# Wider load granularity for x: a 12-slot ring with eight-batch loads, four-batch stores, four-deep pick buffers and a short tail round

A Trainium2 kernel in raw Bass, reviewed for correctness before it was run.

## The reference

~~~python
import numpy as np
import jax
import jax.numpy as jnp
def _softmax(x, axis=-1):
    return jax.nn.softmax(x, axis=axis)
def _gelu(x):
    return jax.nn.gelu(x, approximate=True)
def _silu(x):
    return jax.nn.silu(x)
def _sigmoid(x):
    return jax.nn.sigmoid(x)
def _layernorm(x, axis=-1, eps=1e-05):
    m = jnp.mean(x, axis=axis, keepdims=True)
    v = jnp.var(x, axis=axis, keepdims=True)
    return (x - m) / jnp.sqrt(v + eps)
def _scatter_add(tgt, idx, src, axis=0):
    return tgt.at[idx].add(src)
def _segment_sum(src, seg, n):
    return jax.ops.segment_sum(src, seg, n)
kernel_name = 'mk_cond_resid_d2_seqx_r2_c5e634'
def setup_inputs(seed: int=0):
    np.random.seed(seed)
    _w = jnp.asarray
    def _rec_inputs():
        import jax
        import jax.numpy as jnp
        _rk = jax.random.key(seed)
        x = -7.109e-05 + 0.9999 * jax.random.normal(jax.random.fold_in(_rk, 1), (128, 128, 1024), jnp.float32)
        _lenS = 128 - jax.random.randint(jax.random.fold_in(_rk, 7), (128,), 0, max(1, 128 // 4) + 1, jnp.int32)
        _lenS2 = 128 - jax.random.randint(jax.random.fold_in(_rk, 8), (128,), 0, max(1, 128 // 4) + 1, jnp.int32)
        itok_B_1_198 = jax.random.randint(jax.random.fold_in(_rk, 11), (128,), 1, 199, jnp.int32)
        itok_B_0_7 = jax.random.randint(jax.random.fold_in(_rk, 12), (128,), 0, 8, jnp.int32)
        fside_8xS_0 = -0.00162727 + 0.0609077 * jax.random.normal(jax.random.fold_in(_rk, 13), (8, 128), jnp.float32)
        return (x, itok_B_1_198, itok_B_0_7, fside_8xS_0)
    x, itok_B_1_198, itok_B_0_7, fside_8xS_0 = _rec_inputs()
    def _L0_cond_setup():
        import jax, jax.numpy as jnp
        import numpy as np
        B, C, T = (128, 128, 1024)
        S, D = (200, 128)
        key = jax.random.key(seed)
        k1, k2, k3 = jax.random.split(key, 3)
        x = jax.random.normal(k1, (B, C, T), dtype=jnp.float32)
        conditions = jax.random.randint(k2, (B,), 0, S, dtype=jnp.int64)
        weights = jax.random.normal(k3, (S, C, D), dtype=jnp.float32) / jnp.sqrt(jnp.float32(C))
        return {'x': x, 'conditions': conditions, 'weights': weights}
    _L0_cond_all = _L0_cond_setup()
    _L0_cond_in = {k: v for k, v in _L0_cond_all.items() if k in ('weights',)}
    del _L0_cond_all
    def _L1_cond_setup():
        import jax, jax.numpy as jnp
        import numpy as np
        B, C, T = (64, 128, 1024)
        D, N = (128, 8)
        key = jax.random.key(seed)
        k_x, k_s, k_w, k_b = jax.random.split(key, 4)
        scale = 1.0 / np.sqrt(C)
        x = jax.random.normal(k_x, (B, C, T), dtype=jnp.float32)
        subjects = jax.random.randint(k_s, (B,), 0, N, dtype=jnp.int64)
        weights = jax.random.normal(k_w, (N, C, D), dtype=jnp.float32) * scale
        bias = jax.random.normal(k_b, (N, D), dtype=jnp.float32) * scale
        return {'x': x, 'subjects': subjects, 'weights': weights, 'bias': bias}
    _L1_cond_all = _L1_cond_setup()
    _L1_cond_in = {k: v for k, v in _L1_cond_all.items() if k in ('weights',)}
    del _L1_cond_all
    return {'x': x, 'itok_B_1_198': itok_B_1_198, 'itok_B_0_7': itok_B_0_7, 'fside_8xS_0': fside_8xS_0, 'L0_cond_weights': _L0_cond_in['weights'], 'L1_cond_weights': _L1_cond_in['weights']}
def reference(x, itok_B_1_198, itok_B_0_7, fside_8xS_0, L0_cond_weights, L1_cond_weights):
    import jax
    import jax.numpy as jnp
    def _L0_cond_ref(x, conditions, weights):
        import jax, jax.numpy as jnp
        import numpy as np
        B, C, T = (128, 128, 1024)
        S, D = (200, 128)
        w = weights[conditions]
        return jnp.einsum('bct,bcd->bdt', x, w)
    def _L1_cond_ref(x, subjects, weights, bias):
        import jax, jax.numpy as jnp
        import numpy as np
        B, C, T = (64, 128, 1024)
        D, N = (128, 8)
        w = weights[subjects]
        b = bias[subjects]
        out = jnp.einsum('bct,bcd->bdt', x, w)
        out = out + b[:, :, None]
        return out
    x = x + _L0_cond_ref(x, itok_B_1_198, L0_cond_weights)
    x = x + _L1_cond_ref(x, itok_B_0_7, L1_cond_weights, fside_8xS_0)
    return x
_drawn_inputs = setup_inputs
def setup_inputs(seed=0):
    import zlib
    import numpy as np
    out = dict(_drawn_inputs(seed))
    spreads = {}
    factors = {}
    for name, (base, spread) in spreads.items():
        noise = np.random.default_rng([zlib.crc32(name.encode()), seed]).standard_normal(out[name].shape)
        drawn = base * np.exp(spread * noise) if base else spread * noise
        out[name] = jnp.asarray(drawn.astype(out[name].dtype))
    for name, factor in factors.items():
        out[name] = (out[name] * factor).astype(out[name].dtype)
    return out
~~~

## The kernel before

This version passed the check below.

~~~python
from contextlib import ExitStack
import concourse.bass as bass
from concourse import mybir
F32 = mybir.dt.float32
I32 = mybir.dt.int32
ALU = mybir.AluOpType
ACT = mybir.ActivationFunctionType
def conditioned_residual_kernel(nc, x, cond, w0_t, w1_bias, out):
    NQ, C, QB, T = x.shape
    B = NQ * QB
    N0, _, D = w0_t.shape
    N1 = w1_bias.shape[1]
    assert C == D == 128
    PAIR = 2
    RING = 8
    QUAD = QB // PAIR
    QUADS = RING // QUAD
    PAIRS = B // PAIR
    ROUNDS = PAIRS // RING
    LAST = RING - 1
    ROUND_B = RING * PAIR
    HALF = T // 2
    MB = 2
    YB = 2
    AHEAD = QUADS - 1
    BY_PAIR = 2
    assert QUADS == 4 and QUAD == 2 and PAIRS % RING == 0 and HALF <= 512 and RING % MB == 0 and ROUND_B % YB == 0
    with ExitStack() as ctx:
        def sb(name, shape, dt=F32):
            return ctx.enter_context(nc.sbuf_tensor(name, shape, dt))
        def sem(name):
            return ctx.enter_context(nc.semaphore(name))
        xy = sb("xy", [C, RING, PAIR, T])
        w0_home = sb("w0_home", [C, B, D])
        w0_pick = sb("w0_pick", [C, RING, PAIR, D])
        j_all = sb("j_all", [C, N1, D + 1])
        j_pick = sb("j_pick", [C, RING, PAIR, D + 1])
        m_sb = sb("m_sb", [C, RING, PAIR, D])
        eye = sb("eye", [C, D])
        load_words = sb("load_words", [1, B, 2], I32)
        cond_words = sb("cond_words", [1, 2, B], I32)
        pick_words = sb("pick_words", [1, B, 2], I32)
        cond0_row = sb("cond0_row", [1, B])
        cond0_col = sb("cond0_col", [B, 1])
        ones = sb("ones", [1, B])
        batch_less_b = sb("batch_less_b", [B, B])
        same = sb("same", [B, B])
        same_batch = sb("same_batch", [B, B])
        home_less_b = sb("home_less_b", [B, 1])
        y_ps = ctx.enter_context(nc.psum_tensor("y_ps", [D, YB, 2, HALF], F32))
        m_ps = ctx.enter_context(nc.psum_tensor("m_ps", [C, MB, 512], F32))
        home_ps = ctx.enter_context(nc.psum_tensor("home_ps", [1, 512], F32))
        cond0_ps = ctx.enter_context(nc.psum_tensor("cond0_ps", [B, 512], F32))
        cond_loaded = sem("cond_loaded")
        ones_ready = sem("ones_ready")
        cond0_row_ready = sem("cond0_row_ready")
        cond0_spread = sem("cond0_spread")
        batch_counted = sem("batch_counted")
        home_step = sem("home_step")
        home_turned = sem("home_turned")
        home_ready = sem("home_ready")
        w1_loaded = sem("w1_loaded")
        pair_loaded = [sem(f"pair_loaded{s}") for s in range(QUAD)]
        x_loaded = [sem(f"x_loaded{q}") for q in range(QUADS)]
        w0_loaded = [sem(f"w0_loaded{s}") for s in range(RING)]
        stored = [sem(f"stored{q}") for q in range(QUADS)]
        last_x_loaded = [sem(f"last_x_loaded{n}") for n in range(2 * PAIR)]
        last_stored = sem("last_stored")
        eye_cleared = sem("eye_cleared")
        eye_ready = sem("eye_ready")
        j_ready = sem("j_ready")
        picked = sem("picked")
        product_ready = sem("product_ready")
        m_ready = [sem(f"m_ready{s}") for s in range(MB)]
        y_ready = sem("y_ready")
        left_out = [sem(f"left_out{s}") for s in range(YB)]
        right_out = [sem(f"right_out{s}") for s in range(YB)]
        def half(h):
            return slice(h * HALF, (h + 1) * HALF)
        def slots(q):
            return xy[:, q * QUAD:(q + 1) * QUAD, :, :].rearrange("c s k t -> c (s k t)")
        def quad_of(t, r, q):
            return t[bass.ds(r * QUADS + q, 1), :, :, :].rearrange("n c k t -> (n c) (k t)")
        def pair_of(t, n, s):
            return t[n, :, (s % QUAD) * PAIR:(s % QUAD + 1) * PAIR, :].rearrange("c k t -> c (k t)")
        def stored_once(r, q):
            return r * 16 + (16 if q < BY_PAIR else 0)
        block = ctx.enter_context(nc.Block())
        @block.sync
        def _(sp):
            def words_of(words):
                return nc.values_load_multi_w_load_instructions(
                    words, engines=(mybir.EngineType.SP,), min_val=0, max_val=N0 - 1,
                    skip_runtime_bounds_check_because="the reference indexes a table of N0 rows with each cond word, "
                                                      "and each word of need is 0 or 1")[1]
            def load_one(b, s, i, needed):
                sp.dma_start(w0_home[:, bass.ds(b, 1), :].rearrange("k b c -> k (b c)"),
                             w0_t[bass.ds(i, 1), :, :].rearrange("n k c -> (n k) c"),
                             cond=needed).then_inc(w0_loaded[s], 16)
            def load_w0_first(q):
                words = words_of(cond_words[0:1, 0, q * QB:(q + 1) * QB])
                for k in range(QB):
                    load_one(q * QB + k, q * QUAD + k // PAIR, words[k], None)
            def load_w0(r, s, pairs=1):
                for n in range(s, s + pairs):
                    sp.wait_ge(w0_loaded[n], r * (PAIR * 16))
                b = r * ROUND_B + s * PAIR
                words = words_of(load_words[0:1, bass.ds(b, pairs * PAIR), :].rearrange("o b f -> o (b f)"))
                for k in range(pairs * PAIR):
                    load_one(b + k, s + k // PAIR, words[2 * k], words[2 * k + 1])
            def load_quad(r, q):
                sp.dma_start(slots(q), quad_of(x, r, q)).then_inc(x_loaded[q], 16)
            def load_pair(n, s, loaded):
                sp.dma_start(xy[:, s, :, :].rearrange("c k t -> c (k t)"), pair_of(x, n, s)).then_inc(loaded, 16)
            def wait_out(r, s):
                for k in range(PAIR):
                    b = s * PAIR + k
                    sp.wait_ge(left_out[b % YB], r * (ROUND_B // YB) + (b // YB + 1))
                    sp.wait_ge(right_out[b % YB], r * (ROUND_B // YB) + (b // YB + 1))
            def store_quad(r, q):
                wait_out(r, q * QUAD + QUAD - 1)
                sp.dma_start(quad_of(out, r, q), slots(q)).then_inc(stored[q], 16)
            def store_pair(r, s):
                wait_out(r, s)
                sp.dma_start(pair_of(out, r * QUADS + s // QUAD, s), xy[:, s, :, :].rearrange("c k t -> c (k t)"))\
                  .then_inc(stored[s // QUAD], 16)
            def load_quad_again(r, q):
                sp.wait_ge(stored[q], stored_once(r, q))
                load_quad(r, q)
            def load_w0_of(r, q):
                load_w0(r, q * QUAD, QUAD)
            sp.dma_start(j_all[:].rearrange("c n d -> c (n d)"), w1_bias.rearrange("c n d -> c (n d)"))\
              .then_inc(w1_loaded, 16)
            for s in range(QUAD):
                load_pair(0, s, pair_loaded[s])
            sp.wait_ge(cond_loaded, 16)
            for q in range(QUADS):
                load_w0_first(q)
                if q < QUADS - 1:
                    load_quad(0, q + 1)
            sp.wait_ge(home_ready, 4)
            load_w0(1, 0)
            store_pair(0, 0)
            load_w0(1, 1)
            store_pair(0, 1)
            load_w0(1, 2)
            store_pair(0, 2)
            store_pair(0, 3)
            load_quad_again(1, 0)
            load_w0(1, 3)
            store_quad(0, 2)
            load_quad_again(1, 1)
            load_w0_of(1, 2)
            store_quad(0, 3)
            load_quad_again(1, 2)
            load_w0_of(1, 3)
            with sp.Fori(1, ROUNDS - 1) as r:
                for q in range(QUADS - 1, 2 * QUADS - 1):
                    now = (r + q // QUADS, q % QUADS)
                    after = (r + (q + 1) // QUADS, (q + 1) % QUADS)
                    load_w0_of(*after)
                    store_quad(r + (q - AHEAD) // QUADS, (q - AHEAD) % QUADS)
                    load_quad_again(*now)
            store_quad(ROUNDS - 1, 0)
            sp.wait_ge(stored[QUADS - 1], stored_once(ROUNDS - 1, QUADS - 1))
            load_pair(NQ - 1, LAST - 1, x_loaded[QUADS - 1])
            for k in range(PAIR):
                for h in range(2):
                    sp.dma_start(xy[:, LAST, k, half(h)], x[NQ - 1, :, QB - PAIR + k, half(h)])\
                      .then_inc(last_x_loaded[2 * k + h], 16)
            for q in range(1, QUADS - 1):
                store_quad(ROUNDS - 1, q)
            store_pair(ROUNDS - 1, LAST - 1)
            for k in range(PAIR):
                b = LAST * PAIR + k
                sp.wait_ge(left_out[b % YB], (ROUNDS - 1) * (ROUND_B // YB) + b // YB + 1)
                sp.dma_start(out[NQ - 1, :, QB - PAIR + k, half(0)], xy[:, LAST, k, half(0)]).then_inc(last_stored, 16)
            sp.wait_ge(last_stored, 2 * PAIR * 16)
        @block.gpsimd
        def _(pool):
            def pick(r, s):
                pool.wait_ge(w0_loaded[s], r * (PAIR * 16) + PAIR * 16)
                _, words = nc.values_load_multi_w_load_instructions(
                    pick_words[0:1, bass.ds(r * ROUND_B + s * PAIR, PAIR), :].rearrange("o b f -> o (b f)"),
                    engines=(mybir.EngineType.Pool,),
                    skip_runtime_bounds_check_because="each word is checked against its own range below")
                for k in range(PAIR):
                    home = nc.s_assert_within(words[2 * k], 0, B - 1)
                    i = nc.s_assert_within(words[2 * k + 1], 0, N1 - 1)
                    nc.gpsimd.tensor_copy(w0_pick[:, s, k, :],
                                          w0_home[:, bass.ds(home, 1), :].rearrange("k b c -> k (b c)"))
                    last = nc.gpsimd.tensor_copy(
                        j_pick[:, s, k, :], j_all[:, bass.ds(i, 1), :].rearrange("c n d -> c (n d)"))
                last.then_inc(picked, 1)
            def pick_first(s):
                _, words = nc.values_load_multi_w_load_instructions(
                    cond_words[0:1, 1, s * PAIR:(s + 1) * PAIR], engines=(mybir.EngineType.Pool,),
                    skip_runtime_bounds_check_because="each word is checked against its own range below")
                for k in range(PAIR):
                    i = nc.s_assert_within(words[k], 0, N1 - 1)
                    last = nc.gpsimd.tensor_copy(
                        j_pick[:, s, k, :], j_all[:, bass.ds(i, 1), :].rearrange("c n d -> c (n d)"))
                last.then_inc(picked, 1)
            nc.gpsimd.memset(ones[:], 1.0).then_inc(ones_ready, 1)
            nc.gpsimd.memset(eye[:], 0.0).then_inc(eye_cleared, 1)
            pool.wait_ge(eye_cleared, 1)
            nc.gpsimd.affine_select(out=eye[:], in_=eye[:], compare_op=ALU.not_equal, fill=1.0, base=0,
                                    pattern=[[-1, D]], channel_multiplier=1).then_inc(eye_ready, 1)
            nc.gpsimd.iota(batch_less_b[:], pattern=[[1, B]], base=-B, channel_multiplier=0,
                           allow_small_or_imprecise_dtypes=True).then_inc(batch_counted, 1)
            pool.wait_ge(cond_loaded, 16)
            pool.wait_ge(j_ready, 1)
            for s in range(RING):
                pick_first(s)
            pool.wait_ge(home_ready, 4)
            with pool.Fori(1, ROUNDS) as r:
                for s in range(RING):
                    pool.wait_ge(stored[s // QUAD], stored_once(r, s // QUAD))
                    pick(r, s)
        @block.tensor
        def _(pe):
            def product(r, s, first=False):
                pe.wait_ge(picked, r * RING + (s + 1))
                if first:
                    pe.wait_ge(w0_loaded[s], PAIR * 16)
                if not first or s >= MB:
                    pe.wait_ge(m_ready[s % MB], r * (RING // MB) + s // MB)
                for k in range(PAIR):
                    w0_of_k = w0_home[:, s * PAIR + k, :] if first else w0_pick[:, s, k, :]
                    last = nc.tensor.matmul(m_ps[:, s % MB, k * D:(k + 1) * D], w0_of_k,
                                            j_pick[:, s, k, 0:D], start=True, stop=True)
                last.then_inc(product_ready, 1)
            def results(r, s, k, first=False, last=False):
                b = s * PAIR + k
                if k == 0:
                    if first and s < QUAD:
                        pe.wait_ge(pair_loaded[s], 16)
                    elif not last:
                        pe.wait_ge(x_loaded[s // QUAD], r * 16 + (16 if s >= QUAD else 0))
                    pe.wait_ge(m_ready[s % MB], r * (RING // MB) + (s // MB + 1))
                for h in range(2):
                    if last:
                        pe.wait_ge(last_x_loaded[2 * k + h], 16)
                    if not first or b >= YB:
                        pe.wait_ge((left_out, right_out)[h][b % YB], r * (ROUND_B // YB) + b // YB)
                    nc.tensor.matmul(y_ps[:, b % YB, h, :], m_sb[:, s, k, :], xy[:, s, k, half(h)],
                                     start=True, stop=True).then_inc(y_ready, 1)
            pe.wait_ge(ones_ready, 1)
            pe.wait_ge(cond0_row_ready, 1)
            nc.tensor.matmul(cond0_ps[:, 0:B], ones[:], cond0_row[:], start=True, stop=True)
            nc.tensor.matmul(cond0_ps[:, B:B + 1], cond0_row[:], ones[0:1, 0:1], start=True, stop=True)\
              .then_inc(cond0_spread, 1)
            product(0, 0, first=True)
            pe.wait_ge(eye_ready, 1)
            pe.wait_ge(home_step, 4)
            nc.tensor.matmul(home_ps[0:1, 0:B], home_less_b[:], eye[:], start=True, stop=True)\
              .then_inc(home_turned, 1)
            for s in range(1, RING):
                results(0, s - 1, 0, first=True)
                product(0, s, first=True)
                results(0, s - 1, 1, first=True)
            with pe.Fori(1, ROUNDS) as r:
                results(r - 1, LAST, 0)
                product(r, 0)
                results(r - 1, LAST, 1)
                for s in range(1, RING):
                    results(r, s - 1, 0)
                    product(r, s)
                    results(r, s - 1, 1)
            for k in range(PAIR):
                results(ROUNDS - 1, LAST, k, last=True)
        @block.vector
        def _(dve):
            dve.wait_ge(cond_loaded, 16)
            nc.vector.tensor_copy(cond0_row[:], cond_words[:, 0, :]).then_inc(cond0_row_ready, 1)
            dve.wait_ge(w1_loaded, 16)
            dve.wait_ge(eye_ready, 1)
            nc.vector.tensor_tensor(j_all[:, :, 0:D], j_all[:, :, 0:D],
                                    eye[:].rearrange("c (o d) -> c o d", o=1).to_broadcast([C, N1, D]), ALU.add)\
              .then_inc(j_ready, 1)
            dve.wait_ge(cond0_spread, 1)
            nc.vector.tensor_copy(cond0_col[:], cond0_ps[:, B:B + 1]).then_inc(home_step, 1)
            dve.wait_ge(home_step, 1)
            nc.vector.tensor_scalar(same[:], cond0_ps[:, 0:B], cond0_col[:], None, ALU.is_equal).then_inc(home_step, 1)
            dve.wait_ge(home_step, 2)
            dve.wait_ge(batch_counted, 1)
            nc.vector.tensor_tensor(same_batch[:], same[:], batch_less_b[:], ALU.mult).then_inc(home_step, 1)
            dve.wait_ge(home_step, 3)
            nc.vector.tensor_reduce(home_less_b[:], same_batch[:], mybir.AxisListType.X, ALU.min)\
              .then_inc(home_step, 1)
            nc.vector.tensor_copy(load_words[:, :, 0], cond_words[:, 0, :]).then_inc(home_ready, 1)
            nc.vector.tensor_copy(pick_words[:, :, 1], cond_words[:, 1, :]).then_inc(home_ready, 1)
            dve.wait_ge(home_turned, 1)
            nc.vector.tensor_tensor(load_words[:, :, 1], home_ps[0:1, 0:B], batch_less_b[0:1, :], ALU.is_equal)\
              .then_inc(home_ready, 1)
            nc.vector.tensor_scalar(pick_words[:, :, 0], home_ps[0:1, 0:B], float(B), None, ALU.add)\
              .then_inc(home_ready, 1)
            def sum_m(r, s):
                dve.wait_ge(picked, r * RING + (s + 1))
                dve.wait_ge(product_ready, r * RING + (s + 1))
                nc.vector.tensor_tensor(m_sb[:, s, :, :],
                                        m_ps[:, s % MB, 0:PAIR * D].rearrange("c (k d) -> c k d", k=PAIR),
                                        j_pick[:, s, :, 0:D], ALU.add).then_inc(m_ready[s % MB], 1)
            def left(r, s, k):
                b = s * PAIR + k
                dve.wait_ge(y_ready, r * (2 * ROUND_B) + (2 * b + 1))
                nc.vector.tensor_scalar(xy[:, s, k, half(0)], y_ps[:, b % YB, 0, :], j_pick[:, s, k, D:D + 1], None,
                                        ALU.add).then_inc(left_out[b % YB], 1)
            sum_m(0, 0)
            with dve.Fori(0, ROUNDS - 1) as r:
                for s in range(RING):
                    left(r, s, 0)
                    sum_m(*((r, s + 1) if s < LAST else (r + 1, 0)))
                    left(r, s, 1)
            for s in range(RING):
                left(ROUNDS - 1, s, 0)
                if s < LAST:
                    sum_m(ROUNDS - 1, s + 1)
                left(ROUNDS - 1, s, 1)
        @block.scalar
        def _(act):
            def right(r, s, k):
                b = s * PAIR + k
                if k == 0:
                    act.wait_ge(picked, r * RING + (s + 1))
                act.wait_ge(y_ready, r * (2 * ROUND_B) + (2 * b + 2))
                nc.scalar.activation(xy[:, s, k, half(1)], y_ps[:, b % YB, 1, :], ACT.Identity,
                                     bias=j_pick[:, s, k, D:D + 1]).then_inc(right_out[b % YB], 1)
            act.dma_start(cond_words[:].rearrange("o f b -> o (f b)"), cond).then_inc(cond_loaded, 16)
            with act.Fori(0, ROUNDS - 1) as r:
                for s in range(RING):
                    for k in range(PAIR):
                        right(r, s, k)
            for s in range(RING - 1):
                for k in range(PAIR):
                    right(ROUNDS - 1, s, k)
            for k in range(PAIR):
                b = LAST * PAIR + k
                right(ROUNDS - 1, LAST, k)
                act.wait_ge(right_out[b % YB], (ROUNDS - 1) * (ROUND_B // YB) + b // YB + 1)
                act.dma_start(out[NQ - 1, :, QB - PAIR + k, half(1)], xy[:, LAST, k, half(1)]).then_inc(last_stored, 16)
            for q in range(QUADS):
                act.wait_ge(stored[q], stored_once(ROUNDS, q))
def kernel(x, itok_B_1_198, itok_B_0_7, fside_8xS_0, L0_cond_weights, L1_cond_weights):
    import numpy as np
    import concourse.bacc as bacc
    from concourse.bass_utils import run_bass_kernel_spmd
    nc = bacc.Bacc("TRN2", target_bir_lowering=False, num_devices=1)
    x = np.asarray(x)
    B, C, T = x.shape
    QB = 4
    x_quads = np.ascontiguousarray(x.reshape(B // QB, QB, C, T).transpose(0, 2, 1, 3))
    arrays = {
        "x": x_quads,
        "cond": np.concatenate([np.asarray(itok_B_1_198), np.asarray(itok_B_0_7)]).reshape(1, -1),
        "w0_t": np.ascontiguousarray(np.asarray(L0_cond_weights).transpose(0, 2, 1)),
        "w1_bias": np.concatenate([np.asarray(L1_cond_weights).transpose(1, 0, 2),
                                   np.asarray(fside_8xS_0).T[:, :, None]], axis=2),
    }
    aps = [nc.dram_tensor(name, a.shape, mybir.dt.from_np(a.dtype), kind="ExternalInput").ap()
           for name, a in arrays.items()]
    out = nc.dram_tensor("out", x_quads.shape, mybir.dt.from_np(x.dtype), kind="ExternalOutput").ap()
    conditioned_residual_kernel(nc, *aps, out)
    result = run_bass_kernel_spmd(nc, [arrays], core_ids=[0])
    return np.ascontiguousarray(result.results[0]["out"].transpose(0, 2, 1, 3)).reshape(B, C, T)
~~~

## The change

The input is laid out in groups of eight batches, so that steady-state loads move 4 MiB each, while stores stay at four batches. The `xy` ring grows from 8 to 12 pair slots, giving five full rounds of three eights plus one tail eight. To pay for the space, `w0_pick`, `j_pick` and `m_sb` shrink to four pair slots indexed by `s % PB`, and GpSimd waits on the evacuation counters of the pair four back instead of on the stores. The first eight is loaded in pieces for an early start, and the last eight in pieces for a short finish.

~~~diff
--- before.py
+++ after.py
@@ -5,38 +5,43 @@
 I32 = mybir.dt.int32
 ALU = mybir.AluOpType
 ACT = mybir.ActivationFunctionType
 def conditioned_residual_kernel(nc, x, cond, w0_t, w1_bias, out):
-    NQ, C, QB, T = x.shape
-    B = NQ * QB
+    NE, C, EB, T = x.shape
+    NQ, _, QB, _ = out.shape
+    B = NE * EB
     N0, _, D = w0_t.shape
     N1 = w1_bias.shape[1]
     assert C == D == 128
     PAIR = 2
-    RING = 8
     QUAD = QB // PAIR
+    EIGHT = EB // PAIR
+    EIGHTS = 3
+    RING = EIGHTS * EIGHT
     QUADS = RING // QUAD
     PAIRS = B // PAIR
     ROUNDS = PAIRS // RING
     LAST = RING - 1
     ROUND_B = RING * PAIR
     HALF = T // 2
     MB = 2
     YB = 2
-    AHEAD = QUADS - 1
-    BY_PAIR = 2
-    assert QUADS == 4 and QUAD == 2 and PAIRS % RING == 0 and HALF <= 512 and RING % MB == 0 and ROUND_B % YB == 0
+    PB = 4
+    BY_PAIR = 3
+    END = EIGHT - 1
+    assert NE == ROUNDS * EIGHTS + 1 and EIGHT == 2 * QUAD and HALF <= 512
+    assert RING % MB == 0 and RING % PB == 0 and ROUND_B % YB == 0
     with ExitStack() as ctx:
         def sb(name, shape, dt=F32):
             return ctx.enter_context(nc.sbuf_tensor(name, shape, dt))
         def sem(name):
             return ctx.enter_context(nc.semaphore(name))
         xy = sb("xy", [C, RING, PAIR, T])
         w0_home = sb("w0_home", [C, B, D])
-        w0_pick = sb("w0_pick", [C, RING, PAIR, D])
+        w0_pick = sb("w0_pick", [C, PB, PAIR, D])
         j_all = sb("j_all", [C, N1, D + 1])
-        j_pick = sb("j_pick", [C, RING, PAIR, D + 1])
-        m_sb = sb("m_sb", [C, RING, PAIR, D])
+        j_pick = sb("j_pick", [C, PB, PAIR, D + 1])
+        m_sb = sb("m_sb", [C, PB, PAIR, D])
         eye = sb("eye", [C, D])
         load_words = sb("load_words", [1, B, 2], I32)
         cond_words = sb("cond_words", [1, 2, B], I32)
         pick_words = sb("pick_words", [1, B, 2], I32)
@@ -60,11 +65,14 @@
         home_turned = sem("home_turned")
         home_ready = sem("home_ready")
         w1_loaded = sem("w1_loaded")
         pair_loaded = [sem(f"pair_loaded{s}") for s in range(QUAD)]
-        x_loaded = [sem(f"x_loaded{q}") for q in range(QUADS)]
+        quad_loaded = sem("quad_loaded")
+        x_loaded = [sem(f"x_loaded{e}") for e in range(EIGHTS)]
         w0_loaded = [sem(f"w0_loaded{s}") for s in range(RING)]
         stored = [sem(f"stored{q}") for q in range(QUADS)]
+        last_quad_loaded = sem("last_quad_loaded")
+        last_pair_loaded = sem("last_pair_loaded")
         last_x_loaded = [sem(f"last_x_loaded{n}") for n in range(2 * PAIR)]
         last_stored = sem("last_stored")
         eye_cleared = sem("eye_cleared")
         eye_ready = sem("eye_ready")
@@ -76,14 +84,18 @@
         left_out = [sem(f"left_out{s}") for s in range(YB)]
         right_out = [sem(f"right_out{s}") for s in range(YB)]
         def half(h):
             return slice(h * HALF, (h + 1) * HALF)
-        def slots(q):
-            return xy[:, q * QUAD:(q + 1) * QUAD, :, :].rearrange("c s k t -> c (s k t)")
-        def quad_of(t, r, q):
-            return t[bass.ds(r * QUADS + q, 1), :, :, :].rearrange("n c k t -> (n c) (k t)")
-        def pair_of(t, n, s):
-            return t[n, :, (s % QUAD) * PAIR:(s % QUAD + 1) * PAIR, :].rearrange("c k t -> c (k t)")
+        def slots(s, pairs):
+            return xy[:, s:s + pairs, :, :].rearrange("c s k t -> c (s k t)")
+        def eight_of_x(r, e):
+            return x[bass.ds(r * EIGHTS + e, 1), :, :, :].rearrange("n c k t -> (n c) (k t)")
+        def part_of_x(n, s, pairs):
+            return x[n, :, s * PAIR:(s + pairs) * PAIR, :].rearrange("c k t -> c (k t)")
+        def quad_of_out(r, q):
+            return out[bass.ds(r * QUADS + q, 1), :, :, :].rearrange("n c k t -> (n c) (k t)")
+        def pair_of_out(r, s):
+            return out[r * QUADS + s // QUAD, :, (s % QUAD) * PAIR:(s % QUAD + 1) * PAIR, :].rearrange("c k t -> c (k t)")
         def stored_once(r, q):
             return r * 16 + (16 if q < BY_PAIR else 0)
         block = ctx.enter_context(nc.Block())
         @block.sync
@@ -107,100 +119,117 @@
                 b = r * ROUND_B + s * PAIR
                 words = words_of(load_words[0:1, bass.ds(b, pairs * PAIR), :].rearrange("o b f -> o (b f)"))
                 for k in range(pairs * PAIR):
                     load_one(b + k, s + k // PAIR, words[2 * k], words[2 * k + 1])
-            def load_quad(r, q):
-                sp.dma_start(slots(q), quad_of(x, r, q)).then_inc(x_loaded[q], 16)
-            def load_pair(n, s, loaded):
-                sp.dma_start(xy[:, s, :, :].rearrange("c k t -> c (k t)"), pair_of(x, n, s)).then_inc(loaded, 16)
+            def load_part(n, s, pairs, loaded):
+                sp.dma_start(slots(s, pairs), part_of_x(n, s, pairs)).then_inc(loaded, 16)
+            def load_eight(r, e):
+                sp.dma_start(slots(e * EIGHT, EIGHT), eight_of_x(r, e)).then_inc(x_loaded[e], 16)
             def wait_out(r, s):
                 for k in range(PAIR):
                     b = s * PAIR + k
                     sp.wait_ge(left_out[b % YB], r * (ROUND_B // YB) + (b // YB + 1))
                     sp.wait_ge(right_out[b % YB], r * (ROUND_B // YB) + (b // YB + 1))
             def store_quad(r, q):
                 wait_out(r, q * QUAD + QUAD - 1)
-                sp.dma_start(quad_of(out, r, q), slots(q)).then_inc(stored[q], 16)
+                sp.dma_start(quad_of_out(r, q), slots(q * QUAD, QUAD)).then_inc(stored[q], 16)
             def store_pair(r, s):
                 wait_out(r, s)
-                sp.dma_start(pair_of(out, r * QUADS + s // QUAD, s), xy[:, s, :, :].rearrange("c k t -> c (k t)"))\
-                  .then_inc(stored[s // QUAD], 16)
-            def load_quad_again(r, q):
-                sp.wait_ge(stored[q], stored_once(r, q))
-                load_quad(r, q)
+                sp.dma_start(pair_of_out(r, s), slots(s, 1)).then_inc(stored[s // QUAD], 16)
+            def wait_stored(r, e):
+                for q in range(2 * e, 2 * e + 2):
+                    sp.wait_ge(stored[q], stored_once(r, q))
+            def next_of(r, e):
+                return (r, e + 1) if e + 1 < EIGHTS else (r + 1, 0)
+            def step(r, e):
+                behind = next_of(r - 1, e)
+                load_w0_of(r, 2 * e)
+                store_quad(behind[0], 2 * behind[1])
+                load_w0_of(r, 2 * e + 1)
+                wait_stored(r, e)
+                load_eight(r, e)
+                store_quad(behind[0], 2 * behind[1] + 1)
             def load_w0_of(r, q):
                 load_w0(r, q * QUAD, QUAD)
             sp.dma_start(j_all[:].rearrange("c n d -> c (n d)"), w1_bias.rearrange("c n d -> c (n d)"))\
               .then_inc(w1_loaded, 16)
             for s in range(QUAD):
-                load_pair(0, s, pair_loaded[s])
+                load_part(0, s, 1, pair_loaded[s])
             sp.wait_ge(cond_loaded, 16)
-            for q in range(QUADS):
-                load_w0_first(q)
-                if q < QUADS - 1:
-                    load_quad(0, q + 1)
+            load_w0_first(0)
+            load_part(0, QUAD, QUAD, quad_loaded)
+            load_w0_first(1)
+            for e in range(1, EIGHTS):
+                load_eight(0, e)
+                load_w0_first(2 * e)
+                load_w0_first(2 * e + 1)
             sp.wait_ge(home_ready, 4)
-            load_w0(1, 0)
-            store_pair(0, 0)
-            load_w0(1, 1)
-            store_pair(0, 1)
-            load_w0(1, 2)
-            store_pair(0, 2)
-            store_pair(0, 3)
-            load_quad_again(1, 0)
-            load_w0(1, 3)
-            store_quad(0, 2)
-            load_quad_again(1, 1)
-            load_w0_of(1, 2)
+            load_w0_of(1, 0)
+            for s in range(EIGHT):
+                store_pair(0, s)
+            load_w0_of(1, 1)
+            for s in range(EIGHT, EIGHT + QUAD):
+                store_pair(0, s)
+            wait_stored(1, 0)
+            load_eight(1, 0)
             store_quad(0, 3)
-            load_quad_again(1, 2)
-            load_w0_of(1, 3)
-            with sp.Fori(1, ROUNDS - 1) as r:
-                for q in range(QUADS - 1, 2 * QUADS - 1):
-                    now = (r + q // QUADS, q % QUADS)
-                    after = (r + (q + 1) // QUADS, (q + 1) % QUADS)
-                    load_w0_of(*after)
-                    store_quad(r + (q - AHEAD) // QUADS, (q - AHEAD) % QUADS)
-                    load_quad_again(*now)
-            store_quad(ROUNDS - 1, 0)
-            sp.wait_ge(stored[QUADS - 1], stored_once(ROUNDS - 1, QUADS - 1))
-            load_pair(NQ - 1, LAST - 1, x_loaded[QUADS - 1])
+            for e in range(1, EIGHTS):
+                step(1, e)
+            with sp.Fori(2, ROUNDS) as r:
+                for e in range(EIGHTS):
+                    step(r, e)
+            load_w0_of(ROUNDS, 0)
+            store_quad(ROUNDS - 1, 2)
+            load_w0_of(ROUNDS, 1)
+            wait_stored(ROUNDS, 0)
+            load_part(NE - 1, 0, QUAD, last_quad_loaded)
+            load_part(NE - 1, QUAD, 1, last_pair_loaded)
             for k in range(PAIR):
                 for h in range(2):
-                    sp.dma_start(xy[:, LAST, k, half(h)], x[NQ - 1, :, QB - PAIR + k, half(h)])\
+                    sp.dma_start(xy[:, END, k, half(h)], x[NE - 1, :, EB - PAIR + k, half(h)])\
                       .then_inc(last_x_loaded[2 * k + h], 16)
-            for q in range(1, QUADS - 1):
+            for q in range(3, QUADS):
                 store_quad(ROUNDS - 1, q)
-            store_pair(ROUNDS - 1, LAST - 1)
+            store_quad(ROUNDS, 0)
+            store_pair(ROUNDS, END - 1)
             for k in range(PAIR):
-                b = LAST * PAIR + k
-                sp.wait_ge(left_out[b % YB], (ROUNDS - 1) * (ROUND_B // YB) + b // YB + 1)
-                sp.dma_start(out[NQ - 1, :, QB - PAIR + k, half(0)], xy[:, LAST, k, half(0)]).then_inc(last_stored, 16)
+                b = END * PAIR + k
+                sp.wait_ge(left_out[b % YB], ROUNDS * (ROUND_B // YB) + b // YB + 1)
+                sp.dma_start(out[NQ - 1, :, QB - PAIR + k, half(0)], xy[:, END, k, half(0)]).then_inc(last_stored, 16)
             sp.wait_ge(last_stored, 2 * PAIR * 16)
         @block.gpsimd
         def _(pool):
+            def wait_free(r, s):
+                n, behind = (r, s - PB) if s >= PB else (r - 1, s - PB + RING)
+                for k in range(PAIR):
+                    b = behind * PAIR + k
+                    pool.wait_ge(left_out[b % YB], n * (ROUND_B // YB) + (b // YB + 1))
+                    pool.wait_ge(right_out[b % YB], n * (ROUND_B // YB) + (b // YB + 1))
             def pick(r, s):
+                wait_free(r, s)
                 pool.wait_ge(w0_loaded[s], r * (PAIR * 16) + PAIR * 16)
                 _, words = nc.values_load_multi_w_load_instructions(
                     pick_words[0:1, bass.ds(r * ROUND_B + s * PAIR, PAIR), :].rearrange("o b f -> o (b f)"),
                     engines=(mybir.EngineType.Pool,),
                     skip_runtime_bounds_check_because="each word is checked against its own range below")
                 for k in range(PAIR):
                     home = nc.s_assert_within(words[2 * k], 0, B - 1)
                     i = nc.s_assert_within(words[2 * k + 1], 0, N1 - 1)
-                    nc.gpsimd.tensor_copy(w0_pick[:, s, k, :],
+                    nc.gpsimd.tensor_copy(w0_pick[:, s % PB, k, :],
                                           w0_home[:, bass.ds(home, 1), :].rearrange("k b c -> k (b c)"))
                     last = nc.gpsimd.tensor_copy(
-                        j_pick[:, s, k, :], j_all[:, bass.ds(i, 1), :].rearrange("c n d -> c (n d)"))
+                        j_pick[:, s % PB, k, :], j_all[:, bass.ds(i, 1), :].rearrange("c n d -> c (n d)"))
                 last.then_inc(picked, 1)
             def pick_first(s):
                 _, words = nc.values_load_multi_w_load_instructions(
                     cond_words[0:1, 1, s * PAIR:(s + 1) * PAIR], engines=(mybir.EngineType.Pool,),
                     skip_runtime_bounds_check_because="each word is checked against its own range below")
+                if s >= PB:
+                    wait_free(0, s)
                 for k in range(PAIR):
                     i = nc.s_assert_within(words[k], 0, N1 - 1)
                     last = nc.gpsimd.tensor_copy(
-                        j_pick[:, s, k, :], j_all[:, bass.ds(i, 1), :].rearrange("c n d -> c (n d)"))
+                        j_pick[:, s % PB, k, :], j_all[:, bass.ds(i, 1), :].rearrange("c n d -> c (n d)"))
                 last.then_inc(picked, 1)
             nc.gpsimd.memset(ones[:], 1.0).then_inc(ones_ready, 1)
             nc.gpsimd.memset(eye[:], 0.0).then_inc(eye_cleared, 1)
             pool.wait_ge(eye_cleared, 1)
@@ -214,10 +243,11 @@
                 pick_first(s)
             pool.wait_ge(home_ready, 4)
             with pool.Fori(1, ROUNDS) as r:
                 for s in range(RING):
-                    pool.wait_ge(stored[s // QUAD], stored_once(r, s // QUAD))
                     pick(r, s)
+            for s in range(EIGHT):
+                pick(ROUNDS, s)
         @block.tensor
         def _(pe):
             def product(r, s, first=False):
                 pe.wait_ge(picked, r * RING + (s + 1))
@@ -225,26 +255,33 @@
                     pe.wait_ge(w0_loaded[s], PAIR * 16)
                 if not first or s >= MB:
                     pe.wait_ge(m_ready[s % MB], r * (RING // MB) + s // MB)
                 for k in range(PAIR):
-                    w0_of_k = w0_home[:, s * PAIR + k, :] if first else w0_pick[:, s, k, :]
+                    w0_of_k = w0_home[:, s * PAIR + k, :] if first else w0_pick[:, s % PB, k, :]
                     last = nc.tensor.matmul(m_ps[:, s % MB, k * D:(k + 1) * D], w0_of_k,
-                                            j_pick[:, s, k, 0:D], start=True, stop=True)
+                                            j_pick[:, s % PB, k, 0:D], start=True, stop=True)
                 last.then_inc(product_ready, 1)
             def results(r, s, k, first=False, last=False):
                 b = s * PAIR + k
                 if k == 0:
-                    if first and s < QUAD:
+                    if last:
+                        if s < QUAD:
+                            pe.wait_ge(last_quad_loaded, 16)
+                        elif s < END:
+                            pe.wait_ge(last_pair_loaded, 16)
+                    elif first and s < QUAD:
                         pe.wait_ge(pair_loaded[s], 16)
-                    elif not last:
-                        pe.wait_ge(x_loaded[s // QUAD], r * 16 + (16 if s >= QUAD else 0))
+                    elif first and s < EIGHT:
+                        pe.wait_ge(quad_loaded, 16)
+                    else:
+                        pe.wait_ge(x_loaded[s // EIGHT], r * 16 + (16 if s >= EIGHT else 0))
                     pe.wait_ge(m_ready[s % MB], r * (RING // MB) + (s // MB + 1))
                 for h in range(2):
-                    if last:
+                    if last and s == END:
                         pe.wait_ge(last_x_loaded[2 * k + h], 16)
                     if not first or b >= YB:
                         pe.wait_ge((left_out, right_out)[h][b % YB], r * (ROUND_B // YB) + b // YB)
-                    nc.tensor.matmul(y_ps[:, b % YB, h, :], m_sb[:, s, k, :], xy[:, s, k, half(h)],
+                    nc.tensor.matmul(y_ps[:, b % YB, h, :], m_sb[:, s % PB, k, :], xy[:, s, k, half(h)],
                                      start=True, stop=True).then_inc(y_ready, 1)
             pe.wait_ge(ones_ready, 1)
             pe.wait_ge(cond0_row_ready, 1)
             nc.tensor.matmul(cond0_ps[:, 0:B], ones[:], cond0_row[:], start=True, stop=True)
@@ -266,10 +303,17 @@
                 for s in range(1, RING):
                     results(r, s - 1, 0)
                     product(r, s)
                     results(r, s - 1, 1)
+            results(ROUNDS - 1, LAST, 0)
+            product(ROUNDS, 0)
+            results(ROUNDS - 1, LAST, 1)
+            for s in range(1, EIGHT):
+                results(ROUNDS, s - 1, 0, last=True)
+                product(ROUNDS, s)
+                results(ROUNDS, s - 1, 1, last=True)
             for k in range(PAIR):
-                results(ROUNDS - 1, LAST, k, last=True)
+                results(ROUNDS, END, k, last=True)
         @block.vector
         def _(dve):
             dve.wait_ge(cond_loaded, 16)
             nc.vector.tensor_copy(cond0_row[:], cond_words[:, 0, :]).then_inc(cond0_row_ready, 1)
@@ -297,69 +341,69 @@
               .then_inc(home_ready, 1)
             def sum_m(r, s):
                 dve.wait_ge(picked, r * RING + (s + 1))
                 dve.wait_ge(product_ready, r * RING + (s + 1))
-                nc.vector.tensor_tensor(m_sb[:, s, :, :],
+                nc.vector.tensor_tensor(m_sb[:, s % PB, :, :],
                                         m_ps[:, s % MB, 0:PAIR * D].rearrange("c (k d) -> c k d", k=PAIR),
-                                        j_pick[:, s, :, 0:D], ALU.add).then_inc(m_ready[s % MB], 1)
+                                        j_pick[:, s % PB, :, 0:D], ALU.add).then_inc(m_ready[s % MB], 1)
             def left(r, s, k):
                 b = s * PAIR + k
                 dve.wait_ge(y_ready, r * (2 * ROUND_B) + (2 * b + 1))
-                nc.vector.tensor_scalar(xy[:, s, k, half(0)], y_ps[:, b % YB, 0, :], j_pick[:, s, k, D:D + 1], None,
+                nc.vector.tensor_scalar(xy[:, s, k, half(0)], y_ps[:, b % YB, 0, :], j_pick[:, s % PB, k, D:D + 1], None,
                                         ALU.add).then_inc(left_out[b % YB], 1)
             sum_m(0, 0)
-            with dve.Fori(0, ROUNDS - 1) as r:
+            with dve.Fori(0, ROUNDS) as r:
                 for s in range(RING):
                     left(r, s, 0)
                     sum_m(*((r, s + 1) if s < LAST else (r + 1, 0)))
                     left(r, s, 1)
-            for s in range(RING):
-                left(ROUNDS - 1, s, 0)
-                if s < LAST:
-                    sum_m(ROUNDS - 1, s + 1)
-                left(ROUNDS - 1, s, 1)
+            for s in range(EIGHT):
+                left(ROUNDS, s, 0)
+                if s < END:
+                    sum_m(ROUNDS, s + 1)
+                left(ROUNDS, s, 1)
         @block.scalar
         def _(act):
             def right(r, s, k):
                 b = s * PAIR + k
                 if k == 0:
                     act.wait_ge(picked, r * RING + (s + 1))
                 act.wait_ge(y_ready, r * (2 * ROUND_B) + (2 * b + 2))
                 nc.scalar.activation(xy[:, s, k, half(1)], y_ps[:, b % YB, 1, :], ACT.Identity,
-                                     bias=j_pick[:, s, k, D:D + 1]).then_inc(right_out[b % YB], 1)
+                                     bias=j_pick[:, s % PB, k, D:D + 1]).then_inc(right_out[b % YB], 1)
             act.dma_start(cond_words[:].rearrange("o f b -> o (f b)"), cond).then_inc(cond_loaded, 16)
-            with act.Fori(0, ROUNDS - 1) as r:
+            with act.Fori(0, ROUNDS) as r:
                 for s in range(RING):
                     for k in range(PAIR):
                         right(r, s, k)
-            for s in range(RING - 1):
-                for k in range(PAIR):
-                    right(ROUNDS - 1, s, k)
+            for s in range(END):
+                for k in range(PAIR):
+                    right(ROUNDS, s, k)
             for k in range(PAIR):
-                b = LAST * PAIR + k
-                right(ROUNDS - 1, LAST, k)
-                act.wait_ge(right_out[b % YB], (ROUNDS - 1) * (ROUND_B // YB) + b // YB + 1)
-                act.dma_start(out[NQ - 1, :, QB - PAIR + k, half(1)], xy[:, LAST, k, half(1)]).then_inc(last_stored, 16)
+                b = END * PAIR + k
+                right(ROUNDS, END, k)
+                act.wait_ge(right_out[b % YB], ROUNDS * (ROUND_B // YB) + b // YB + 1)
+                act.dma_start(out[NQ - 1, :, QB - PAIR + k, half(1)], xy[:, END, k, half(1)]).then_inc(last_stored, 16)
             for q in range(QUADS):
-                act.wait_ge(stored[q], stored_once(ROUNDS, q))
+                act.wait_ge(stored[q], stored_once(ROUNDS, q) + (16 if q < QUAD else 0))
 def kernel(x, itok_B_1_198, itok_B_0_7, fside_8xS_0, L0_cond_weights, L1_cond_weights):
     import numpy as np
     import concourse.bacc as bacc
     from concourse.bass_utils import run_bass_kernel_spmd
     nc = bacc.Bacc("TRN2", target_bir_lowering=False, num_devices=1)
     x = np.asarray(x)
     B, C, T = x.shape
-    QB = 4
-    x_quads = np.ascontiguousarray(x.reshape(B // QB, QB, C, T).transpose(0, 2, 1, 3))
+    EB, QB = 8, 4
+    x_eights = np.ascontiguousarray(x.reshape(B // EB, EB, C, T).transpose(0, 2, 1, 3))
     arrays = {
-        "x": x_quads,
+        "x": x_eights,
         "cond": np.concatenate([np.asarray(itok_B_1_198), np.asarray(itok_B_0_7)]).reshape(1, -1),
         "w0_t": np.ascontiguousarray(np.asarray(L0_cond_weights).transpose(0, 2, 1)),
         "w1_bias": np.concatenate([np.asarray(L1_cond_weights).transpose(1, 0, 2),
                                    np.asarray(fside_8xS_0).T[:, :, None]], axis=2),
     }
     aps = [nc.dram_tensor(name, a.shape, mybir.dt.from_np(a.dtype), kind="ExternalInput").ap()
            for name, a in arrays.items()]
-    out = nc.dram_tensor("out", x_quads.shape, mybir.dt.from_np(x.dtype), kind="ExternalOutput").ap()
+    out = nc.dram_tensor("out", (B // QB, C, QB, T), mybir.dt.from_np(x.dtype), kind="ExternalOutput").ap()
     conditioned_residual_kernel(nc, *aps, out)
     result = run_bass_kernel_spmd(nc, [arrays], core_ids=[0])
     return np.ascontiguousarray(result.results[0]["out"].transpose(0, 2, 1, 3)).reshape(B, C, T)
~~~

## The check

The check is the build for the chip, then a run in the instruction-level simulator with its race detector on. The run must end, and the outputs must be finite and agree with the reference within bounds. The ways it can end:

A. it passes
B. a data race: two accesses to the same memory (SBUF, PSUM or DRAM) that nothing orders, a PSUM bank conflict among them
C. a semaphore race: a wait that different increments can meet, or an increment or clear that is not ordered with a wait and can change what the wait sees
D. deadlock or hang: instructions wait on each other for ever, whether the build finds the cycle, the simulator stops, or the run times out
E. NaN or inf turns up in an output or on the way
F. wrong values: finite, but they differ from the reference by more than the check allows
G. a read of memory that was never written or still holds another tile's data, or an access out of bounds
H. the build refuses the kernel: no space, an operand or instruction that the hardware rules do not allow, or a check of the builder such as low-precision accumulation
I. the chip stops the program with an error

## The review, before the run

**Constants.** NE=16, NQ=32, RING=12, QUADS=6, ROUNDS=5, ROUND_B=24, END=3. The assert `NE == ROUNDS * EIGHTS + 1` gives 16 = 16.

**Space.** `xy` takes 98,304 bytes per partition and `w0_home` 65,536. With the rest the total is about 186,440, which fits the roughly 208 KiB usable. PSUM stays at 4+2+1+1 = 8 banks. About 50 semaphores are used.

**Pick buffers, the main new hazard.** `j_pick[s % 4]` is read by PE (product), DVE (`sum_m`, `left`) and ACT (`right`).
- `wait_free` waits for `left_out` and `right_out` of both batches of the pair four back. For s<4 that is (r-1, s+8), value (r-1)*12+s+9, which is the right count.
- `left` follows `y_ready`, which follows `m_ready` and the product, so the PE reads of `w0_pick` are covered too.
- `pick_first` applies the wait from s=4.
- `m_sb[s % 4]` is rewritten after `picked`, which carries the same wait, so the result matmuls that read it are done.

**`stored` counts.** Quads 0 to 2 are stored by pairs in round 0 (32 each), quads 3 to 5 by one DMA (16). `BY_PAIR = 3` matches `stored_once`. Final values:
- quads 0 and 1: 32+4*16+16 = 112, against 96+16 waited
- quad 2: 96
- quads 3 to 5: 80

**`x_loaded` counts.** Eight 0 of round 0 uses `pair_loaded` and `quad_loaded`, so `x_loaded[0]` reaches r*16 and the others r*16+16, as PE waits. The tail uses its own semaphores, and slot END waits per half.

**`xy` reuse.** `load_eight(r, e)` follows `wait_stored(r, e)` on quads 2e and 2e+1, exactly its four slots. The tail loads follow `wait_stored(ROUNDS, 0)`.

**Deadlock on SP.** `results(r, s, 1)` follows `product(r, s+1)`, except at the kernel's last pair, so each other store needs the next slot's w0.
- `store_quad(r,1)` needs slot 4, loaded in `step(r,1)`, earlier.
- `store_quad(r-1,3)` needs slot 8 of r-1, loaded in `step(r-1,2)`.
- `store_quad(r-1,5)` needs slot 0 of r, loaded in `step(r,0)`.
- `store_quad(4,5)` needs `load_w0_of(ROUNDS, 0)`, already issued.
- `store_quad(5,0)` needs slot 2, from `load_w0_of(ROUNDS, 1)`.

Of the products, `home_ready` depends only on `product(0,0)` and thus on `pick_first(0)`, which does not wait for an evacuation.

**`w0_loaded`.** SP waits r*32 on each slot before adding round r, so no later increment can stand in for an earlier one.

**Loop ends.** DVE's loop over rounds 0 to 4 ends with `sum_m(5,0)`, and the tail runs `sum_m(5,1..3)`. ACT runs 120 batches and then 8. `picked` reaches 64. `last_stored` gets four DMAs, 64.

**Indices.** `eight_of_x` peaks at 14 in the loop. `pick_words` ends at 128. `quad_of_out(5,0)` is 30, and `pair_of_out(5,2)` is out[31, :, 0:2]. The host transposes agree with both layouts. The longest DMA row is 32 KiB.

**Least trusted place.** In `pick(1, s)`, `w0_home[home]` may come from round 0, and the pool waits only on its own slot's `w0_loaded`.
- At `pick(1,0)` the evacuation of slot 8 implies `product(0,9)`, so PE has seen slots 0 to 9. Batches 20 to 23 are not proven landed.
- At `pick(1,1)` batches 22 and 23 are not. From `pick(1,2)` all are.
- A fault needs batch 24 or 25 to repeat the condition of one of 20 to 23, or 26 or 27 that of 22 or 23. That is about 12 pairs at 1/198 each, near 6%.
- The previous version passed. The round-0 loads are also issued well before.

Numerics are unchanged: fp32, same operations.

A 88%, B 5%, C 1%, D 2%, E 0.5%, F 1%, G 1%, H 1%, I 0.5%.
Forecast: A

## The result

The version passed the check. It also gave the right result on a Trainium2 chip.

## Which parts matter

Each of these was run through the same check:

- the change without its part at lines 202 to 242 (from `j_pick[:, s, k, :], j_all[:, bass.ds(i, 1), :].rearrange("c n d -> c (`) of the kernel before: was refused by the build ("IndexError: index 4 for dimension 1 is out of range [0, 4) for [128, 4, 2, 129]. Note bass does not support negative indexing. /   line 399, in kernel: conditioned_residual_kernel(nc, *aps, out) /   line 199, in conditioned_residual_kernel: @block.gpsimd")

## Why

**What the runs decide.** The full version passed the check and was right on the chip. The one run with a part left out was refused by the build with "IndexError: index 4 for dimension 1 is out of range [0, 4) for [128, 4, 2, 129]". The shape is `j_pick`'s, and old line 202 is the copy in `pick_first`, so slot 4 is the first index out of range. The run shows that `s % PB` is needed there. The build stopped in the GpSimd block, so it decides nothing about semaphores. The rest below comes from reading the code.

**Four-deep pick buffers.** `j_pick[:, s % PB]` is read by PE, DVE and ACT, and `w0_pick` by PE. `wait_free` waits for `left_out` and `right_out` of both batches of the pair four back. For s < 4 it uses round r-1, slot s+8, so the value is (r-1)*12+s+9. These evacuations follow `y_ready`, which follows `m_ready` and the product. `sum_m` may rewrite `m_sb` because it waits on `picked`, which comes after the same wait.
- A distance of more than four would let a copy overwrite a bias still in use (not run).
- A distance of one would deadlock (not run). In PE order `product(r, s)` comes before `results(r, s - 1, 1)`. The pool would hold back the pick that this product needs until that later result had been evacuated.

**Store counts.** Quads 0 to 2 get two pair stores in round 0, quads 3 to 5 one store. `BY_PAIR = 3` makes `stored_once(1, 2)` 32, the full total. With the old value 2, the wait would be 16, which partial increments of two stores can meet (not run). The last waits are 112, 96 and 80, which are the totals.

**Load counts.** The first eight uses `pair_loaded` and `quad_loaded`, so `x_loaded[0]` stands at r*16 once round r's eight has landed, while the other two stand at r*16+16. PE waits for exactly these: `r * 16 + (16 if s >= EIGHT else 0)`. Had the first eight also incremented `x_loaded[0]`, the waits for eight 0 in the later rounds would be met at least one load early (not run).

**SP order.** Each store, except those of the kernel's last pair, needs the product of the next slot, so that slot's w0 load must be issued first. Both stores of a `step` need loads issued before that step began. The store of quad 5 of round r-1 needs slot 0 of round r, issued in `step(r, 0)`, one step earlier, or outside the steps for r = 1 and r = ROUNDS.

**Tail.** The last trip of DVE's loop runs `sum_m(5, 0)`. PE issues `product(ROUNDS, 0)` between the two last results of round 4, and the pool runs `pick(ROUNDS, s)` after its loop. `picked` ends at 64.

**Not settled.** `pick(1, 0)` and `pick(1, 1)` may read a round-0 `w0_home` entry whose own load no completion wait covers: batches 20 to 23 for the first, 22 and 23 for the second. It matters only if batch 24 to 27 repeats one of those conditions, about 6% of draws. The runs shown do not say whether the tested input has such a repeat.

## On a chip

The chip run gave the right result, but nothing shown says how many runs or inputs it covers, so the `w0_home` window in the first two picks of round 1 is not shown closed for an input with a matching repeat. Issue order on the SP queue alone does not prove it closed: the Trainium skill's page "DMA: Bandwidth & Descriptors" states that DMAs sharing an engine and queue may finish their data writes out of order, and that the ordering a kernel author has is the completion semaphore. The same page has a semaphore increment land after every earlier write of its own engine, which may narrow the window when a later load of the waited pair really runs, but `cond=needed` can skip that load.

## The review in hindsight

The forecast was right. The deciding steps were the value of `wait_free`, (r-1)*12+s+9, carried through `y_ready` and `picked` to every reader of the shrunk buffers, and the list pairing stores on SP with the w0 loads they need. The count of `stored` per quad closed the reuse of `xy`.

One step is weak. For the `w0_home` window the review adds "The round-0 loads are also issued well before" and that the previous version "passed". Both argue from timing and from one passing run, not from an order. The code shows that, when `cond=needed` skips both loads of the waited pair, no wait covers slots 10 and 11 of round 0 before `pick(1, 0)`. The review did put a number on the risk, about 6%, and kept 5% for B, which is fair. The passing run does not show the window closed.

## What to carry to other kernels

When a ring is made shallower than the loop that indexes it, check that every index is wrapped and that the reuse wait covers every reader, on each engine, at the new distance. The build caught an unwrapped index here, but that says nothing about the waits. When some groups are stored or loaded in more pieces than others, recount each semaphore to its full total, because a partial DMA count does not tell which bytes have landed. A data-dependent read of an earlier load needs its own proof of a completion wait; one passing input does not supply it.
